# A change to a kernel

A Trainium2 kernel in raw Bass. Each change is traced through the code before it is run; then its result is given, and at the end why.

## The inputs

From the reference program:

~~~python
kernel_name = 'mk_xattn_ffn_d2_seqx_r4_0787e5'
~~~

The reference program's inputs, by name, type and shape:

~~~text
x: float32 [2, 1024, 256]
ctx_1024: float32 [2, 77, 256]
L0_xattn_Wq: float32 [256, 16, 64]
L0_xattn_Wk: float32 [256, 16, 64]
L0_xattn_Wv: float32 [256, 16, 64]
L0_xattn_scale_q: float32 [64]
L0_xattn_scale_k: float32 [64]
L0_xattn_Wo: float32 [16, 64, 256]
L0_xattn_bo: float32 [256]
L0_ffn_router_w: float32 [256, 8]
L0_ffn_w_in: float32 [8, 256, 256]
L0_ffn_b_in: float32 [8, 256]
L0_ffn_w_out: float32 [8, 256, 256]
L0_ffn_b_out: float32 [8, 256]
L1_xattn_W: float32 [256, 512]
L1_xattn_b: float32 [256]
L1_ffn_router_w: float32 [8, 256]
L1_ffn_router_b: float32 [8]
L1_ffn_w1: float32 [8, 1024, 256]
L1_ffn_b1: float32 [8, 1024]
L1_ffn_w2: float32 [8, 256, 1024]
L1_ffn_b2: float32 [8, 256]
~~~

## The kernel

This version passes the check below. Parts that the changes do not touch are left out, as marked.

~~~python
import math
from contextlib import ExitStack
import concourse.bass as bass
from concourse import mybir
F32, F16, I32, U32 = mybir.dt.float32, mybir.dt.float16, mybir.dt.int32, mybir.dt.uint32
ALU = mybir.AluOpType
ACT = mybir.ActivationFunctionType
AX = mybir.AxisListType
P = 128
RSQRT_SEED = 0x5F3759DF
def product(shape):
    r = 1
    for n in shape:
        r *= n
    return r
def carve(region, at, shape, dt):
    size = 2 if dt == F16 else 4
    end = at + product(shape) * size
    v = region[:, at // 4:(end + 3) // 4]
    if dt != F32:
        v = v.bitcast(dt)
    if len(shape) > 1:
        names = [f"d{n}" for n in range(len(shape))]
        v = v.rearrange(f"p ({' '.join(names)}) -> p {' '.join(names)}", **dict(zip(names[1:], shape[1:])))
    return v, end
class LayerNorm:
    def __init__(self, n, sem, region, at, ps, D, tiles):
        self.n, self.ps = n, ps
        self.full32, at = carve(region, at, [2, D], F32)
        self.rows, at = carve(region, at, [2, 2 * D], F16)
        self.xT, at = carve(region, at, [2, 2 * D // P, P], F16)
# ... lines 32 to 35 left out
        self.before = n // 2 * tiles
        self.hi = sem(f"ln{n}_hi")
        self.lo = sem(f"ln{n}_lo")
        self.tr = sem(f"ln{n}_transposed")
# ... lines 40 to 45 stand in the diff
    DC = D // P
    NT = T // P
    NB = 2
    L = ctx_t.shape[1] // NB
    DH = scale_q.shape[0]
    HE = wq.shape[1]
    NH = HE // DH
    NP = NH // 2
    PW = 2 * L
    NS = NH * L
    KC = math.ceil(NS / P)
# ... lines 57 to 63 stand in the diff
    PS = 1024.0
    LN_EPS, RMS_EPS = 1e-5, 1e-6
    CH = 1024
    NEG = -3.0e38
    VW_FIRST = 12
    VW_STEP = 4
    with ExitStack() as ctx:
        def sb(name, shape, dt):
            return ctx.enter_context(nc.sbuf_tensor(name, shape, dt))
        sems = {}
        def sem(name):
            if name not in sems:
                sems[name] = ctx.enter_context(nc.semaphore(name))
            return sems[name]
        W1R = sb("w1_region", [P, 16384], F32)
        W2R = sb("w2_region", [P, 16384], F32)
        WBR = sb("wb_region", [P, 8192], F32)
        X = sb("x_res", [P, NT, D], F32)
        SLR = sb("slot_region", [P, 4096], F32)
        STG = sb("staging", [P, 2, CH], F32)
        w1s, _ = carve(W1R, 0, [E * 2 * DC * H1], F16)
        w2s, _ = carve(W2R, 0, [E * 2 * (H1 // P) * D], F16)
        wb_in, at = carve(WBR, 0, [E * 2 * DC * H0], F16)
        wb_out, at = carve(WBR, at, [E * 2 * (H0 // P) * D], F16)
        PSUM = ctx.enter_context(nc.psum_tensor("banks", [P, 8, 512], F32))
        bank = [PSUM[:, i, :] for i in range(8)]
        def half(k, n):
            return bank[k][:, 256 * n:256 * n + 256].bitcast(F16).rearrange("p (a b) -> p a b", b=P)
        zt, at = carve(W1R, 0, [NP, NB, 2 * P + PW], F32)
        pb2, at = carve(W1R, at, [KC * P], F32)
        vwf, at = carve(W1R, at, [4, D], F32)
        onehot0, _ = carve(W1R, 32768, [2 * NT, P], F16)
        ln0 = LayerNorm(0, sem, W1R, at, half(0, 0), D, NT)
        ln1 = LayerNorm(1, sem, W1R, ln0.end, half(0, 1), D, NT)
        ctx_s, at = carve(W1R, ln1.end, [DC, NB * L], F32)
        cw2, at = carve(W1R, at, [DC, D], F32)
        cmb, at = carve(W1R, at, [DC, NB, P], F32)
        cmean, at = carve(W1R, at, [DC, NB], F32)
        cb_s, at = carve(W1R, at, [NB, D], F32)
        route0, _ = carve(W1R, ln1.end, [1600], F32)
        assert at <= 65536
        wk_s, at = carve(WBR, 0, [DC, HE], F32)
        wv_s, at = carve(WBR, at, [DC, HE], F32)
        wo_s, at = carve(WBR, at, [NP, D], F32)
        assert at <= 32768
        wq_h, at = carve(W2R, 0, [DC, HE], F16)
        wq_l, at = carve(W2R, at, [DC, HE], F16)
        kbh, at = carve(W2R, at, [NP, NB, 2, L], F16)
        kbl, at = carve(W2R, at, [NP, NB, 2, L], F16)
        vw, at = carve(W2R, at, [NB, KC, 2, D], F16)
        qsq, at = carve(W2R, at, [NP, P], F32)
        pb01, at = carve(W2R, at, [2, KC * P], F32)
        qh, at = carve(W2R, at, [NP, P], F16)
        ql, at = carve(W2R, at, [NP, P], F16)
        pth_at = at
        pth, at = carve(W2R, at, [KC, P], F16)
        ptl, at = carve(W2R, at, [KC, P], F16)
        bo_row, at = carve(W2R, at, [D], F32)
        ident_f, at = carve(W2R, at, [P], F32)
        heads2, at = carve(W2R, at, [P], F32)
# ... lines 124 to 126 left out
        k_tmp, _ = carve(W2R, pth_at, [2, NP * NB * L // 2], F32)
        ksq = pb[1][:, 0:NP * NB * L].rearrange("p (j c) -> p j c", j=NP)
        ident_h = sb("ident_h", [P, P], F16)
        before = sb("before", [P, P], F32)
        ones = sb("ones", [P, P], F32)
        first8 = sb("first8", [P, E], F32)
        iota_r = sb("iota_r", [P, P], F16)
        tokens = sb("tokens", [P, NT, 2], F32)
        ctx_bias = sb("ctx_bias", [P, NB, 2, D], F16)
        wc = sb("wc", [P, 2, DC, D], F16)
        rws = sb("rws", [P, 2, 2, DC, E], F16)
# ... lines 138 to 145 left out
        heads = sb("heads", [P, max(4 * NH, 2 * max(NSLOTS))], F32)
# ... lines 147 to 149 left out
        lg = sb("lg", [P, NT, E], F32)
        gates = sb("gates", [P, 2, NT], F32)
        slots = sb("slots", [P, NT, 2], U32)
# ... lines 153 to 161 stand in the diff
        chunks.append((cw1_t.rearrange("(c p) n -> p c n", p=P), wc[:, 0, :, :], wc[:, 1, :, :]))
        chunks.append((None, rws[:, 0, :, :, :].rearrange("p a b c -> p (a b c)"),
                       rws[:, 1, :, :, :].rearrange("p a b c -> p (a b c)")))
# ... lines 165 to 174 left out
        for store, src in ((w1s, w1_t), (w2s, w2_t)):
            v = store.rearrange("p (e s n) -> p e s n", s=2, n=per)
            for e in range(E):
                for part in range(per // CH):
                    c = slice(part * CH, (part + 1) * CH)
# ... lines 180 to 186 left out
        spare, _ = carve(W2R, (E - 2) * 2 * CH * 4, [2, CH], F32)
# ... lines 188 to 190 left out
        def staged(k):
            hi = chunks[k][1]
            v = raw(k)[:, 0:product(hi.shape[1:])]
            if len(hi.shape) == 3:
                v = v.rearrange("p (a b) -> p a b", a=hi.shape[1])
            return v
        moes = []
        for layer, (H, wa, wb, b_s) in enumerate(((H0, wb_in, wb_out, b_in0_s), (H1, w1s, w2s, b1_s))):
            m = Moe()
            m.H, m.HC, m.wa, m.wb, m.b = H, H // P, wa, wb, b_s
# ... lines 201 to 207 stand in the diff
                m.g, at = carve(W1R, 65536 - 8192, [2, m.HC, m.SW], F32)
                m.hh, at = carve(W1R, at, [2, m.HC, m.SW], F16)
                m.hl, at = carve(W1R, at, [2, m.HC, m.SW], F16)
                m.b2, _ = carve(W2R, 65536 - 8192, [E * D], F32)
            else:
                m.hh, at = carve(WBR, 0, [2, m.HC, m.SW], F16)
                m.hl, at = carve(WBR, at, [2, m.HC, m.SW], F16)
                m.g, at = carve(WBR, at, [2, m.HC, m.SW], F32)
                assert at <= 24576
                m.b2, _ = carve(WBR, 24576, [E * D], F32)
            moes.append(m)
        w_slot = STG[:, :, :].rearrange("p a b -> p (a b)").bitcast(F16).rearrange("p (s n) -> p s n", n=H1)
        NG_BUF = 3
        yg, at = carve(WBR, 0, [NG_BUF, 2, D], F32)
        ln2 = LayerNorm(2, sem, WBR, at, half(0, 0), D, NT)
# ... lines 223 to 231 stand in the diff
        GP = 4
        groups = [(a, min(a + GP, KC)) for a in range(0, KC, GP)]
        NG = len(groups)
# ... lines 235 to 242 left out
        LAST = slice(FULL * 6, NH)
        def slot_columns(m, j):
            return bank[7 * (j % 2)].bitcast(F16)[:, 0:2 * DC * m.SW].rearrange("p (c t) -> p c t", t=m.SW)
        def slot_banks(m, j):
            b = 5 if m.A == 2 else 5 + j % 2
            return PSUM[:, b:b + m.A, 0:D]
# ... lines 249 to 251 left out
        def made(layer, n):
            return layer * NSLOTS[0] + n
        def up_done(layer, n):
            return (sem("half_up"), 2 * n) if layer else (sem("slot_h"), n)
        def gathered(layer, j):
            k = j % moes[layer].RING
            first = TILES[0] * len(range(k, NSLOTS[0], moes[0].RING)) if layer and k < moes[0].RING else 0
            return sem(f"rows_gathered{k}"), 16 * (first + TILES[layer] * (j // moes[layer].RING + 1))
        block = ctx.enter_context(nc.Block())
        @block.sync
        def _(sp):
            def load(dst, src, name):
                sp.dma_start(dst, src).then_inc(sem(name), 16)
            def stage(k):
                if k in RINGED:
                    if k < RINGED.start + 2:
                        sp.wait_ge(sem("attn_done"), NT)
                    else:
                        sp.wait_ge(sem(f"chunk_lo{k % 2}"), k // 2 - 1)
                elif k >= 2:
                    sp.wait_ge(sem(f"chunk_lo{k % 2}"), k // 2)
                    if k == RINGED.stop:
                        sp.wait_ge(sem(f"chunk_lo{1 - k % 2}"), k // 2)
                loaded = sem(f"chunk_loaded{k % 4}")
                src = chunks[k][0]
                if src is None:
                    n = DC * E
                    for layer, w in enumerate((rw0, rw1_t)):
                        sp.dma_start(STG[:, k % 2, layer * n:(layer + 1) * n].rearrange("p (c e) -> p c e", c=DC),
# ... lines 281 to 283 left out
                dst = raw(k)[:, 0:product(src.shape[1:])]
                if len(src.shape) == 3:
                    dst = dst.rearrange("p (a b) -> p a b", a=src.shape[1])
                sp.dma_start(dst, src).then_inc(loaded, 16)
# ... lines 288 to 296 left out
            load(X[:, 0:q4, :], xv[:, 0:q4, :], "x_loaded0")
# ... lines 298 to 302 left out
            sp.wait_ge(sem("bo_zeroed"), 1)
            load(bo_row[NS % P:NS % P + 1, :], bo.rearrange("(o n) -> o n", o=1), "bo_loaded")
            for g in range(1, 4):
                load(X[:, g * q4:(g + 1) * q4, :], xv[:, g * q4:(g + 1) * q4, :], f"x_loaded{g}")
            for k in range(2, PRE):
                stage(k)
            load(b_in0_s[:, :], b_in0, "b_in0_loaded")
# ... lines 310 to 319 stand in the diff
                keep_rows(ln1, i)
                stage(PRE + 2 + i)
            yv = y_dram.rearrange("(j a p) d -> j p a d", a=TILES[0], p=P)
            def keep_y(j):
                sp.wait_ge(sem("y_ready"), j + 1)
                sp.dma_start(yv[j], moes[0].y[:, j % moes[0].YB]).then_inc(sem(f"y_kept0_{j % moes[0].YB}"), 16)
            for k in RINGED[0:2]:
                stage(k)
            sp.wait_ge(sem("routed"), 1)
            load(moes[0].b2, b_out0.partition_broadcast(P), "b2_loaded0")
            for j in range(NSLOTS[0] + 4):
# ... lines 331 to 335 left out
                    keep_y(j - 4)
            load(moes[1].b2, b2.partition_broadcast(P), "b2_loaded1")
            for i in range(NT):
# ... lines 339 to 350 stand in the diff
            chain = [0]
            def link(ins):
                chain[0] += 1
                ins.then_inc(sem("pool_chain"), 1)
                pool.wait_ge(sem("pool_chain"), chain[0])
# ... lines 356 to 368 left out
            for t in (ident_h[:, :], ident_f):
                link(g.memset(t, 0.0))
                link(g.affine_select(out=t, in_=t, compare_op=ALU.not_equal, fill=1.0, base=0,
                                     pattern=[[-1, P]], channel_multiplier=1))
            link(g.memset(ones[:, :], 1.0))
            link(g.affine_select(out=before[:, :], in_=ones[:, :], compare_op=ALU.is_gt, fill=0.0, base=0,
                                 pattern=[[1, P]], channel_multiplier=-1))
            link(g.iota(first8[:, :], pattern=[[-1, E]], base=E, channel_multiplier=0,
                        allow_small_or_imprecise_dtypes=True))
            link(g.iota(tokens[:, :, 0], pattern=[[P, NT]], base=1, channel_multiplier=1,
                        allow_small_or_imprecise_dtypes=True))
            link(g.iota(tokens[:, :, 1], pattern=[[-P, NT]], base=-1, channel_multiplier=-1,
                        allow_small_or_imprecise_dtypes=True))
            g.iota(iota_r[:, :], pattern=[[1, P]], base=0, channel_multiplier=0,
# ... lines 383 to 390 left out
            def rstd(o, i):
# ... lines 392 to 396 left out
                g.tensor_scalar(r[:, 1:2], mv[:, o.n, i % 2, 0:1], r[:, 0:1], -1.0, ALU.mult, ALU.mult).then_inc(o.rstd, 1)
            def rstd_both(a, b):
# ... lines 399 to 406 left out
                for o, i in ((ln2, a), (ln3, b)):
                    r = rv[:, o.n, i % 2, :]
                    g.tensor_scalar(r[:, 1:2], mv[:, o.n, i % 2, 0:1], r[:, 0:1], -1.0, ALU.mult, ALU.mult).then_inc(
# ... lines 410 to 416 left out
            def scale_scores(i):
                pool.wait_ge(sem("scores_shifted"), i + 1)
                g.tensor_tensor(p_rows(i), p_rows(i), rq[:, i % 2, :, None].to_broadcast([P, NH, L]),
                                ALU.mult).then_inc(sem("scores_scaled"), 1)
            def norm_weights(i):
                pool.wait_ge(sem("row_sums"), i + 1)
                g.tensor_tensor(p_rows(i), p_rows(i), rs[:, :, None].to_broadcast([P, NH, L]),
                                ALU.mult).then_inc(sem("weights_ready"), 1)
# ... lines 425 to 443 left out
            def number_tokens(layer):
                NQ = NQS[layer]
                at_q = routes[layer][:, 128:128 + NT * NQ].bitcast(F16).rearrange("p (n q) -> p n q", q=NQ)
                num = tokens[:, :, :].rearrange("p t c -> p (t c)")[:, :, None].to_broadcast([P, 2 * NT, NQ])
                pool.wait_ge(sem("tiles_hot"), layer + 1)
                g.tensor_tensor(at_q, at_q, num, ALU.mult).then_inc(sem("places"), 1)
            def gather_rows(layer, j):
# ... lines 451 to 460 stand in the diff
                number_tokens(layer)
                pool.wait_ge(sem("routed"), layer + 1)
# ... lines 463 to 468 stand in the diff
                    pool.wait_ge(sem("back_ready"), 1)
                for j in range(m.NSLOT + 3 * layer):
                    if j + m.AHEAD < m.NSLOT:
# ... lines 472 to 478 left out
                if layer == 0:
                    for b in range(m.YB):
                        pool.wait_ge(sem(f"y_kept0_{b}"), 16 * len(range(b, m.NSLOT, m.YB)))
            def gather_y(layer, i, ring):
                n = ring.shape[1]
                for c in range(2):
                    if i >= n:
                        pool.wait_ge(sem(f"y_used{layer}"), 2 * (i - n) + c + 1)
                    g.indirect_dma_start(
                        out=ring[:, i % n, c, :], out_offset=None, in_=y_dram,
                        in_offset=bass.IndirectOffsetOnAxis(ap=slots[:, i, c:c + 1], axis=0)).then_inc(
# ... lines 490 to 501 stand in the diff
                    gather_y(0, s, yg)
                if 0 <= s - 5 and s - 2 < NT:
                    rstd_both(s - 2, s - 5)
                elif 0 <= s - 5:
                    rstd(ln3, s - 5)
                elif 0 <= s - 2:
                    rstd(ln2, s - 2)
# ... lines 509 to 514 stand in the diff
            def split_hi(k):
                act.wait_ge(sem(f"chunk_loaded{k % 4}"), 16 * (k // 4 + 1))
                if chunks[k][0] is None:
                    act.wait_ge(sem("router_loaded"), 16)
                s_.activation(chunks[k][1], staged(k), ACT.Copy, scale=WS).then_inc(sem(f"chunk_hi{k % 2}"), 1)
                if k % 2 == 0 or k >= NCH - LATE:
                    act.wait_ge(sem(f"chunk_hi{k % 2}"), k // 2 + 1)
                    s_.activation(staged(k), staged(k), ACT.Copy, scale=WS).then_inc(sem("chunk_scaled"), 1)
            for j in range(NP):
                act.wait_ge(sem("k_done"), j + 1)
                s_.activation(ksq[:, j, :], bank[3 + j % 2][:, 0:NB * L], ACT.Square).then_inc(sem("k_sq"), 1)
# ... lines 526 to 528 left out
            for j in range(NP):
                act.wait_ge(sem("vt_done"), j + 1)
                for h in range(2):
                    rows = slice(h * DH, (h + 1) * DH)
                    s_.activation(zt[rows, j, :, P + h * L:P + (h + 1) * L], bank[1 + j % 2][rows, 0:NB * L].rearrange(
                        "p (b k) -> p b k", b=NB), ACT.Copy).then_inc(sem("vt_copied"), 1)
            def k_hi():
                act.wait_ge(sem("k_normed"), 1)
                act.wait_ge(sem("kb_zeroed"), 1)
                for h in range(2):
                    rows = slice(h * DH, (h + 1) * DH)
                    s_.activation(kbh[rows, :, :, h, :], kf[rows].rearrange("p j (b k) -> p j b k", b=NB),
                                  ACT.Copy).then_inc(sem("kb_hi"), 1)
            def vw_hi(n):
# ... lines 543 to 545 left out
                s_.activation(vwf[:, n % 4, :], bank[6 + n % 2][:, 0:D], ACT.Copy, scale=WS)
                s_.activation(vw[:, n // KC, n % KC, 0, :], bank[6 + n % 2][:, 0:D], ACT.Copy, scale=WS).then_inc(
                    sem("vw_hi"), 1)
            def norm(o, i):
# ... lines 550 to 553 left out
                s_.activation(o.full32[:, i % 2, :], X[:, i, :], ACT.Identity, bias=r[:, 1:2], scale=r[:, 0:1]).then_inc(
                    o.full, 1)
            def norm_hi(o, i):
                act.wait_ge(o.full, i + 1)
                if i >= 2:
                    act.wait_ge(o.tr, i - 1)
                    if o.n in (1, 3):
                        act.wait_ge(sem(f"rows_kept{o.n}_{i % 2}"), 16 * (i // 2))
                s_.activation(o.rows[:, i % 2, 0:D], o.full32[:, i % 2, :], ACT.Copy).then_inc(o.hi, 1)
            def columns(o, i, user, earlier=0):
# ... lines 564 to 566 left out
                s_.activation(o.xT[:, i % 2], o.ps, ACT.Copy).then_inc(o.cols, 1)
            def q_hi(i):
# ... lines 569 to 571 left out
                s_.activation(qh, q_ps, ACT.Copy).then_inc(sem("q_hi"), 1)
                if i >= 1:
                    act.wait_ge(sem("ssq_done"), i)
                s_.activation(qsq, q_ps, ACT.Square, scale=1.0 / WS).then_inc(sem("q_sq"), 1)
            def exp(i):
                act.wait_ge(sem("scores_scaled"), i + 1)
                v = pb[i % 3][:, 0:NS]
                s_.activation(v, v, ACT.Exp, scale=1.0 / (WS * WS)).then_inc(sem("exp_done"), 1)
            def pt_hi(i, n):
# ... lines 581 to 584 left out
                s_.activation(pth[:, a:b, :], bank[6 + (NG * i + n) % 2][:, 0:(b - a) * P].rearrange(
                    "p (c t) -> p c t", t=P), ACT.Copy).then_inc(sem("pt_hi"), 1)
# ... lines 587 to 619 left out
            def route(layer):
                act.wait_ge(sem("route_shift"), layer + 1)
                r = routes[layer]
                s_.activation(r[:, 0:NT * E], r[:, 0:NT * E], ACT.Exp).then_inc(sem("route_exp"), 1)
                s_.activation(r[:, 1152:1152 + NT], r[:, 1152:1152 + NT], ACT.Exp).then_inc(sem("route_exp"), 1)
            def gelu(layer, j):
                m = moes[layer]
                v = m.g[:, j % 2]
                act.wait_ge(sem("h_biased"), made(layer, j + 1))
                s_.activation(v, v, ACT.Gelu_apprx_tanh).then_inc(sem("gelu"), 1)
                act.wait_ge(sem("gelu"), made(layer, j + 1))
                if j >= 2:
                    act.wait_ge(sem("slot_y"), made(layer, j - 1))
                s_.activation(m.hh[:, j % 2], v, ACT.Copy).then_inc(sem("h_hi"), 1)
            route(0)
            act.wait_ge(sem("gates_ready"), 1)
            for s in range(NSLOTS[0] + 1):
                if s < NSLOTS[0] and PRE + A_CH + s < NCH - LATE:
                    split_hi(PRE + A_CH + s)
                if s >= 1:
                    gelu(0, s - 1)
            act.wait_ge(sem("y_ready"), made(0, NSLOTS[0]))
# ... lines 642 to 650 left out
                if 0 <= s - 3 < NT:
                    columns(ln2, s - 3, "linear_done")
                if 0 <= s - 6 < NT:
                    columns(ln3, s - 6, "logits_done", NT)
# ... lines 655 to 669 stand in the diff
            chain = [0]
            def link(ins):
                chain[0] += 1
                ins.then_inc(sem("dve_chain"), 1)
                dve.wait_ge(sem("dve_chain"), chain[0])
            dve.wait_ge(sem("scales_loaded"), 4 * 16)
            link(v.tensor_tensor(sks[:, 2:3], sks[:, 0:1], sks[:, 1:2], ALU.mult))
            link(v.tensor_scalar(sks[:, 3:4], sks[:, 2:3], WS / math.sqrt(DH), None, ALU.mult))
            dve.wait_ge(sem("ctx_loaded"), 16)
            link(v.tensor_reduce(cmean, ctx_s.rearrange("p c (b k) -> p c b k", b=NB), axis=AX.X, op=ALU.add))
            v.tensor_scalar(cmb, cmean[:, :, :, None].to_broadcast([P, DC, NB, P]), 1.0 / L, None,
                            ALU.mult).then_inc(sem("mean_ready"), 1)
            for j in range(NP):
# ... lines 683 to 685 left out
                v.tensor_scalar(ksq[:, j, :], bank[5][:, 0:NB * L], 1.0 / DH, RMS_EPS, ALU.mult, ALU.add).then_inc(
                    sem("k_ms"), 1)
            def stats(o, i):
                link(v.bn_stats(st6[:, o.n, :], X[:, i, :]))
# ... lines 690 to 699 left out
            for part in range(2):
                kp = kv[:, part * half_n:(part + 1) * half_n]
                link(v.tensor_scalar(y.bitcast(I32), kp.bitcast(I32), -0.5, float(RSQRT_SEED), ALU.mult, ALU.add))
                for n in range(3):
                    link(v.tensor_tensor(t, y, y, ALU.mult))
                    link(v.scalar_tensor_tensor(out=t, in0=t, scalar=-0.5, in1=kp, op0=ALU.mult, op1=ALU.mult))
                    link(v.scalar_tensor_tensor(out=y if n < 2 else kp, in0=t, scalar=1.5, in1=y, op0=ALU.add,
                                                op1=ALU.mult))
            v.scalar_tensor_tensor(out=pb[0][:, 0:NS], in0=pb[0][:, 0:NS], scalar=sks[:, 3:4], in1=kv,
                                   op0=ALU.mult, op1=ALU.mult).then_inc(sem("k_normed"), 1)
            for b in range(NB):
                dve.wait_ge(sem("mean_done"), b + 1)
                dve.wait_ge(sem("cb_loaded"), 32)
                v.tensor_tensor(cb_s[:, b, :], bank[3 + b][:, 0:D], cb_s[:, b, :], ALU.add).then_inc(
                    sem("ctx_bias_ready"), 1)
                dve.wait_ge(sem("ctx_bias_ready"), b + 1)
                link(v.tensor_scalar(ctx_bias[:, b, 0, :], cb_s[:, b, :], WS, None, ALU.mult))
                link(v.scalar_tensor_tensor(out=ctx_bias[:, b, 1, :], in0=cb_s[:, b, :], scalar=WS,
                                            in1=ctx_bias[:, b, 0, :], op0=ALU.mult, op1=ALU.subtract))
            def k_lo():
                for h in range(2):
                    dve.wait_ge(sem("kb_hi"), h + 1)
                    rows = slice(h * DH, (h + 1) * DH)
                    v.tensor_tensor(kbl[rows, :, :, h, :], kf[rows].rearrange("p j (b k) -> p j b k", b=NB),
                                    kbh[rows, :, :, h, :], ALU.subtract).then_inc(sem("kb_ready"), 1)
            def split_lo(k):
                dve.wait_ge(sem("chunk_hi1"), k // 2 + 1)
                v.scalar_tensor_tensor(out=chunks[k][2], in0=staged(k), scalar=WS, in1=chunks[k][1],
                                       op0=ALU.mult, op1=ALU.subtract).then_inc(sem("chunk_lo1"), 1)
# ... lines 729 to 732 left out
            def q_ms(i):
# ... lines 734 to 738 left out
                v.tensor_scalar(rq[:, i % 2, :], SSQ, 1.0 / DH, RMS_EPS, ALU.mult, ALU.add).then_inc(sem("q_ms"), 1)
# ... lines 740 to 755 left out
            def sums(i):
# ... lines 757 to 762 left out
                v.tensor_scalar(rs[:, :], rs[:, :], PS, None, ALU.mult).then_inc(sem("row_sums"), 1)
# ... lines 764 to 771 left out
            def add_attn(i):
                dve.wait_ge(sem("attn_done"), i + 1)
                dve.wait_ge(ln0.full, i + 1)
                v.scalar_tensor_tensor(out=X[:, i, :], in0=o_ps, scalar=1.0 / (WS * PS), in1=X[:, i, :],
                                       op0=ALU.mult, op1=ALU.add).then_inc(sem("attn_added"), 1)
                dve.wait_ge(sem("attn_added"), i + 1)
            def logits(layer, i):
                dve.wait_ge(sem("logits_done"), NT * layer + i + 1)
                if layer == 0:
                    v.tensor_scalar(lg[:, i, :], LOG[i % 2], 1.0 / WS, None, ALU.mult).then_inc(sem("logits_read"), 1)
                else:
                    if i == 0:
                        dve.wait_ge(sem("rb_loaded"), 16)
                    v.scalar_tensor_tensor(out=lg[:, i, :], in0=LOG1[i % 2], scalar=1.0 / WS, in1=rbb[:, :],
                                           op0=ALU.mult, op1=ALU.add).then_inc(sem("logits_read"), 1)
# ... lines 787 to 822 left out
            def route(layer):
                r = routes[layer]
                SW, NQ, NSLOT = moes[layer].SW, NQS[layer], NSLOTS[layer]
                def cut(n):
                    return r[:, n * P:n * P + NT * E]
                def te(a):
                    return a.rearrange("p (t e) -> p t e", e=E)
                def et(a):
                    return a.rearrange("p (e t) -> p e t", e=E)
                ex, m1, m2, best = cut(0), r[:, 1024:1024 + NT], r[:, 1152:1152 + NT], r[:, 1088:1088 + NT]
# ... lines 833 to 840 left out
                for c, m in enumerate((m1, m2)):
                    link(v.tensor_reduce(m, cur, axis=AX.X, op=ALU.max))
                    link(v.tensor_tensor(te(cand), cur, m[:, :, None].to_broadcast([P, NT, E]), ALU.is_equal))
                    link(v.tensor_tensor(te(cand), te(cand), f8, ALU.mult))
                    link(v.tensor_reduce(best, te(cand), axis=AX.X, op=ALU.max))
                    link(v.tensor_tensor(te(oh[c]), f8, best[:, :, None].to_broadcast([P, NT, E]), ALU.is_equal))
                    if c == 0:
                        link(v.scalar_tensor_tensor(out=te(masked), in0=te(oh[0]), scalar=NEG, in1=cur,
                                                    op0=ALU.mult, op1=ALU.add))
                        cur = te(masked)
                v.tensor_tensor(hot, oh[0], oh[1], ALU.add).then_inc(sem("hot"), 1)
                link(v.tensor_tensor(te(ex), lg[:, :, :], m1[:, :, None].to_broadcast([P, NT, E]), ALU.subtract))
                v.tensor_tensor(m2, m2, m1, ALU.subtract).then_inc(sem("route_shift"), 1)
# ... lines 854 to 856 left out
                link(v.tensor_tensor_scan(incl, ones[:, 0:NT * E], tot, 0.0, ALU.mult, ALU.add))
                ends = et(incl)[:, :, NT - 1]
                start, cnt, tiles, tend, base = (counts[:, 8 * k:8 * k + 8] for k in range(5))
# ... lines 860 to 863 left out
                link(v.tensor_scalar(ci, cnt, float(SW - 1), None, ALU.add))
                link(v.tensor_scalar(ci, ci, SW.bit_length() - 1, None, ALU.logical_shift_right))
                link(v.tensor_copy(tiles, ci))
                link(v.tensor_tensor_scan(tend, ones[:, 0:E], tiles, 0.0, ALU.mult, ALU.add))
                link(v.tensor_tensor(base, tend, tiles, ALU.subtract))
                link(v.scalar_tensor_tensor(out=base, in0=base, scalar=float(SW), in1=start, op0=ALU.mult,
                                            op1=ALU.subtract))
                link(v.tensor_tensor(masked, incl, tot, ALU.subtract))
                link(v.tensor_tensor(et(masked), et(masked), base[:, :, None].to_broadcast([P, E, NT]), ALU.add))
                pos = cand
                link(v.tensor_tensor(te(pos), bank[7][:, 256:256 + NT * E].rearrange("p (t e) -> p t e", e=E),
                                     masked.rearrange("p (e t) -> p t e", e=E), ALU.add))
                both = r[:, P:3 * P].rearrange("p (c n) -> p c n", c=2)
                link(v.tensor_tensor(both, both, pos[:, None, :].to_broadcast([P, 2, NT * E]), ALU.mult))
                link(v.tensor_reduce(hot[:, 0:2 * NT].rearrange("p (c t) -> p c t", c=2),
                                     both.rearrange("p c (t e) -> p c t e", e=E), axis=AX.X, op=ALU.add))
                link(v.tensor_copy(slots[:, :, :], hot[:, 0:2 * NT].rearrange("p (c t) -> p t c", c=2)))
                rr, qq = (r[:, k:k + 2 * NT] for k in (1280, 1312))
                sv = slots[:, :, :].rearrange("p t c -> p (t c)")
                link(v.tensor_scalar(hot[:, 0:2 * NT].bitcast(U32), sv, P - 1, None, ALU.bitwise_and))
# ... lines 884 to 892 stand in the diff
                                    rr[:, n, None].to_broadcast([P, NT, P]), ALU.is_equal).then_inc(sem("rows_hot"), 1)
                ge_e = r[:, 1376:1376 + NSLOT * (E - 1)].rearrange("p (s e) -> p s e", e=E - 1)
                link(v.tensor_tensor(ge_e, iota_r[:, 0:NSLOT, None].to_broadcast([P, NSLOT, E - 1]),
                                     tend[:, None, 0:E - 1].to_broadcast([P, NSLOT, E - 1]), ALU.is_ge))
                es = r[:, 1376 + NSLOT * (E - 1):1376 + NSLOT * E]
                link(v.tensor_reduce(es, ge_e, axis=AX.X, op=ALU.add))
                link(v.tensor_copy(expert[:, 0, 0:NSLOT], es))
                link(v.tensor_scalar(expert[:, 1, 0:NSLOT], es, float(2 * DC * moes[layer].H), None, ALU.mult))
                dve.wait_ge(sem("tokens_done"), layer + 1)
                sign, which = (r[:, k:k + NQ] for k in (1344, 1408))
                link(v.tensor_scalar(sign, bank[6][:, 0:NQ], 0.0, -2.0, ALU.is_lt, ALU.mult))
                link(v.scalar_tensor_tensor(out=which, in0=sign, scalar=1.0, in1=bank[6][:, 0:NQ], op0=ALU.add,
                                            op1=ALU.mult))
# ... lines 906 to 926 stand in the diff
            def slot_weights(j, a):
                m = moes[1]
                if j >= 1:
                    dve.wait_ge(sem("half_up"), 2 * (j - 1) + a + 1)
                half = slice(a * m.H // 2, (a + 1) * m.H // 2)
                src = m.wa[:, bass.ds(expert_of[j] * (2 * DC * m.H), 2 * DC * m.H)].rearrange("p (s n) -> p s n", n=m.H)
                v.tensor_copy(w_slot[:, :, half], src[:, :, half]).then_inc(sem("slot_weights"), 1)
            def slot_bias(layer, j):
                m = moes[layer]
                dve.wait_ge(*up_done(layer, j + 1))
                if j >= 2:
                    dve.wait_ge(sem("h_lo"), made(layer, j - 1))
                bias = m.b[:, bass.ds(expert_of[j] * m.HC, m.HC)]
                v.scalar_tensor_tensor(out=m.g[:, j % 2], in0=hidden(m, j), scalar=1.0 / WS,
                                       in1=bias[:, :, None].to_broadcast([P, m.HC, m.SW]),
                                       op0=ALU.mult, op1=ALU.add).then_inc(sem("h_biased"), 1)
            def slot_lo(layer, j):
                m = moes[layer]
                dve.wait_ge(sem("h_hi"), made(layer, j + 1))
                v.tensor_tensor(m.hl[:, j % 2], m.g[:, j % 2], m.hh[:, j % 2], ALU.subtract).then_inc(sem("h_lo"), 1)
            def slot_out(layer, j):
# ... lines 948 to 954 stand in the diff
                                       op0=ALU.mult, op1=ALU.add).then_inc(sem("y_ready"), 1)
            expert_of = {}
            def slots_of_first():
                dve.wait_ge(sem("b_in0_loaded"), 16)
                dve.wait_ge(sem("b2_loaded0"), 16)
                n = NSLOTS[0]
                for s in range(n + LAG + 2):
                    if 0 <= s - LAG - 2 < n:
                        slot_out(0, s - LAG - 2)
                    if s < n:
                        slot_cols(0, s)
# ... lines 966 to 968 left out
                    if 0 <= s - LAG < n:
                        slot_lo(0, s - LAG)
# ... lines 971 to 973 left out
            def slots_of_last():
# ... lines 975 to 978 left out
                n = NSLOTS[1]
                for s in range(-1, n + LAG + 1):
                    if s + 1 < n:
                        slot_cols(1, s + 1)
# ... lines 983 to 985 left out
                    if 0 <= s < n:
                        slot_bias(1, s)
                    if 0 <= s - LAG - 1 < n:
# ... lines 989 to 1000 stand in the diff
                v.scalar_tensor_tensor(out=X[:, i, :], in0=c_ps[i % 2], scalar=1.0 / WS, in1=X[:, i, :],
                                       op0=ALU.mult, op1=ALU.add).then_inc(sem("linear_added"), 1)
            route(0)
# ... lines 1004 to 1008 left out
            for s in range(NT + 9):
                a, b = s - 2, s - 5
                if 0 <= a < NT:
                    dve.wait_ge(sem(f"y_gathered0_{a % NG_BUF}"), 32 * (a // NG_BUF + 1))
                    v.scalar_tensor_tensor(out=X[:, a, :], in0=yg[:, a % NG_BUF, 0, :], scalar=gates[:, 0, a:a + 1],
                                           in1=X[:, a, :], op0=ALU.mult, op1=ALU.add).then_inc(sem("y_used0"), 1)
                if 0 <= b < NT:
                    add_linear(b)
                if 0 <= a < NT:
                    dve.wait_ge(sem("y_used0"), 2 * a + 1)
                    v.scalar_tensor_tensor(out=X[:, a, :], in0=yg[:, a % NG_BUF, 1, :], scalar=gates[:, 1, a:a + 1],
                                           in1=X[:, a, :], op0=ALU.mult, op1=ALU.add).then_inc(sem("y_used0"), 1)
                if 0 <= b < NT:
                    dve.wait_ge(sem("linear_added"), b + 1)
                    stat_b = mark(v.bn_stats(st6[:, ln3.n, :], X[:, b, :]))
                if 0 <= a < NT:
                    dve.wait_ge(sem("y_used0"), 2 * a + 2)
                    stat_a = mark(v.bn_stats(st6[:, ln2.n, :], X[:, a, :]))
# ... lines 1027 to 1045 left out
                    norm_lo(ln2, s - 3)
                if 0 <= s - 6 < NT:
                    norm_lo(ln3, s - 6)
                if 0 <= s - 9 < NT:
# ... lines 1050 to 1059 stand in the diff
            def mm(o, a, b, start, stop):
                return t.matmul(o, a, b, start=start, stop=stop)
            def three(o, ah, al, bh, bl, first, last):
                mm(o, ah, bh, first, False)
# ... lines 1064 to 1112 left out
            def transposed(o, i):
# ... lines 1114 to 1116 left out
                for c in range(2 * DC):
                    last = t.transpose(o.ps[:, c, :], o.rows[:, i % 2, c * P:(c + 1) * P], ident_h[:, :])
# ... lines 1119 to 1218 left out
            def route(layer):
# ... lines 1220 to 1226 left out
                NQ = NQS[layer]
# ... lines 1228 to 1235 left out
            def slot_tr(layer, j):
                m = moes[layer]
                pe.wait_ge(*gathered(layer, j))
                if j >= 2:
                    pe.wait_ge(sem("slot_cols"), made(layer, j - 1))
# ... lines 1241 to 1245 left out
                last.then_inc(sem("slot_tr"), 1)
            def slot_up_first(j):
# ... lines 1248 to 1250 left out
                pe.wait_ge(sem("slot_cols"), j + 1)
# ... lines 1252 to 1260 left out
            def slot_up_last(j):
                m = moes[1]
                pe.wait_ge(sem("slot_cols"), made(1, j + 1))
                if j >= 2:
                    pe.wait_ge(sem("h_biased"), made(1, j - 1))
# ... lines 1266 to 1274 left out
            def slot_down(layer, j):
# ... lines 1276 to 1278 left out
                pe.wait_ge(sem("h_lo"), made(layer, j + 1))
                if j >= 3 - m.A:
                    pe.wait_ge(sem("y_ready"), made(layer, j - 2 + m.A))
# ... lines 1282 to 1307 left out
            def linear(i):
                pe.wait_ge(ln2.cols, i + 1)
                if i >= 2:
                    pe.wait_ge(sem("linear_added"), i - 1)
# ... lines 1312 to 1330 left out
def kernel(**inputs):
# ... lines 1332 to 1335 left out
    D = a["x"].shape[-1]
    P_ = 128
    E = a["L0_ffn_b_in"].shape[0]
    def per_part(b):
        return b.reshape(E, -1, P_).transpose(2, 0, 1).reshape(P_, -1)
    def by_partition(w, n=1):
        w = w.reshape(E // n, n, -1, P_, w.shape[-1]).transpose(0, 3, 1, 2, 4)
        return w.reshape(E // n, P_, -1)
    arrays = {
        "x": a["x"].reshape(-1, D),
        "ctx_t": a["ctx_1024"].reshape(-1, D).T,
        "wq": a["L0_xattn_Wq"].reshape(D, -1),
        "wk": a["L0_xattn_Wk"].reshape(D, -1),
        "wv": a["L0_xattn_Wv"].reshape(D, -1),
        "scale_q": a["L0_xattn_scale_q"],
        "scale_k": a["L0_xattn_scale_k"],
        "wo": a["L0_xattn_Wo"].reshape(-1, D),
# ... lines 1353 to 1357 left out
        "b_out0": a["L0_ffn_b_out"].reshape(-1),
        "cw1_t": a["L1_xattn_W"][:, :D].T,
        "cw2_t": a["L1_xattn_W"][:, D:].T,
        "cb": a["L1_xattn_b"],
        "rw1_t": a["L1_ffn_router_w"].T,
# ... lines 1363 to 1365 left out
        "w2_t": by_partition(a["L1_ffn_w2"].transpose(0, 2, 1)),
        "b2": a["L1_ffn_b2"].reshape(-1),
    }
# ... lines 1369 to 1375 stand in the diff
~~~

## The check

Each version is built for the chip and then run in the instruction-level simulator with its race detector on. The run must end, and the outputs must be finite and agree with the reference within bounds. A version can fail by a data race, a semaphore race, a deadlock, NaN or inf, wrong values, a read of memory that it has not written, or a refusal by the build. The simulator fills memory that was never written with NaN and refuses most reads of bytes that still belong to an earlier tile.

## Change 1, to the kernel above

~~~diff
--- before.py
+++ after.py
@@ -40,6 +40,8 @@
         self.cols = sem(f"ln{n}_columns")
 class Moe:
     pass
+def slots_of_tiles(rows, experts, tiles):
+    return (rows + experts * (tiles * P - 1)) // (tiles * P)
 def build(nc, x, ctx_t, wq, wk, wv, scale_q, scale_k, wo, bo, rw0, w_in0, b_in0, w_out0, b_out0,
           cw1_t, cw2_t, cb, rw1_t, rb1, w1_t, b1, w2_t, b2, out):
     T, D = x.shape
@@ -57,7 +59,7 @@
     E = rw0.shape[1]
     H0, H1 = b_in0.shape[1] * P // E, b1.shape[1] * P // E
     TILES = (2, 1)
-    NSLOTS = [(2 * T + E * (a * P - 1)) // (a * P) for a in TILES]
+    NSLOTS = [slots_of_tiles(2 * T, E, a) for a in TILES]
     NQS = [a * n for a, n in zip(TILES, NSLOTS)]
     LAG = 2
     WS = 64.0
@@ -153,9 +155,10 @@
         index = sb("index", [P, max(NQS)], U32)
         back = lg[:, :, :].rearrange("p t e -> p (t e)")[:, 0:NQS[1]].bitcast(U32)
         expert = heads[:, 0:2 * max(NSLOTS)].bitcast(I32).rearrange("p (a s) -> p a s", a=2)
-        rows_dram = nc.dram_tensor("normed_rows", [T, 2 * D], F16).ap()
+        ROW1 = 2 * D + 4
+        rows_dram = [nc.dram_tensor("normed_rows", [T, 2 * D], F16).ap(),
+                     nc.dram_tensor("gated_rows", [T, ROW1], F16).ap()]
         y_dram = nc.dram_tensor("sorted_y", [NQS[0] * P, D], F32).ap()
-        y_token = nc.dram_tensor("token_y", [2 * (T + 1) + NQS[1] * P, D], F32).ap()
         chunks = []
         for dc in range(DC):
             chunks.append((wq[dc * P:(dc + 1) * P, :], wq_h[:, dc, :], wq_l[:, dc, :]))
@@ -201,7 +204,7 @@
             m.A, m.NSLOT, m.NQ = TILES[layer], NSLOTS[layer], NQS[layer]
             m.SW = m.A * P
             m.RING, m.AHEAD, m.YB = ((3, 2, 3), (8, 4, 4))[layer]
-            m.rows, at = carve(SLR, 0, [m.RING, m.A, 2 * D], F16)
+            m.rows, at = carve(SLR, 0, [m.RING, m.A, (2 * D, ROW1)[layer]], F16)
             m.xT, at = carve(SLR, at, [2, 2 * DC, m.SW], F16)
             m.y, at = carve(SLR, at, [m.YB, m.A, D], F32)
             if layer == 0:
@@ -223,9 +226,10 @@
         ln3 = LayerNorm(3, sem, WBR, ln2.end, half(1, 0), D, NT)
         onehot1, at = carve(SLR, 0, [2 * NT, P], F16)
         route1, at = carve(SLR, at, [1700], F32)
+        second, at = carve(SLR, at, [NQS[1]], F32)
+        slot_gates, at = carve(SLR, at, [NQS[1]], F32)
         assert ln3.end <= 24576 and at <= 16384
-        yg1, _ = carve(W1R, 0, [NT, 2, D], F32)
-        last_groups = [range(0, 1), range(1, 4), range(4, 8), range(8, 12), range(12, 15), range(15, NT)]
+        token_gates = gates[:, :, :].rearrange("p c t -> p (c t)").rearrange("p (t c) -> p t c", c=2)
         behind = route1[:, 1040:1040 + NQS[1]]
         routes = [route0, route1]
         onehots = [onehot0, onehot1]
@@ -310,10 +314,10 @@
             load(b1_s[:, :], b1, "b1_loaded")
             load(rbb[:, :], rb1.partition_broadcast(P), "rb_loaded")
             sp.wait_ge(sem("vw_done"), NB * KC)
-            rows_v = rows_dram.rearrange("(t p) d -> t p d", p=P)
+            rows_v = [r.rearrange("(t p) d -> t p d", p=P) for r in rows_dram]
             def keep_rows(o, i):
                 sp.wait_ge(o.lo, i + 1)
-                sp.dma_start(rows_v[i], o.rows[:, i % 2, :]).then_inc(sem(f"rows_kept{o.n}_{i % 2}"), 16)
+                sp.dma_start(rows_v[o.n // 2][i, :, 0:2 * D], o.rows[:, i % 2, :]).then_inc(sem(f"rows_kept{o.n}_{i % 2}"), 16)
             stage(PRE)
             stage(PRE + 1)
             for i in range(NT):
@@ -339,12 +343,13 @@
                 keep_rows(ln3, i)
             for k in range(NCH - LATE + 2, NCH):
                 stage(k)
-            ov = out.rearrange("(t p) d -> p t d", p=P)
-            for group in last_groups:
-                t = slice(group.start, group.stop)
-                sp.wait_ge(sem("y_used1"), 2 * group.stop)
-                sp.dma_start(ov[:, t, :], X[:, t, :]).then_inc(sem("out_stored"), 16)
-            sp.wait_ge(sem("out_stored"), 16 * len(last_groups))
+            ov = out[1:T + 1, :].rearrange("(t p) d -> p t d", p=P)
+            sp.wait_ge(sem("linear_added"), NT)
+            for t in (slice(0, NT // 2), slice(NT // 2, NT)):
+                sp.dma_start(ov[:, t, :], X[:, t, :]).then_inc(sem("residual_out"), 16)
+            sp.wait_ge(sem("gates_ready"), 2)
+            sp.dma_start(rows_v[1][:, :, 2 * D:ROW1].rearrange("t p k -> p t k"),
+                         token_gates.bitcast(F16)).then_inc(sem("gates_kept"), 16)
         @block.gpsimd
         def _(pool):
             g = nc.gpsimd
@@ -451,10 +456,10 @@
                 m = moes[layer]
                 for a in range(m.A):
                     if j >= m.RING:
-                        pool.wait_ge(sem("slot_tr"), made(layer, j - m.RING + 1))
+                        pool.wait_ge(sem("slot_cols" if layer else "slot_tr"), made(layer, j - m.RING + 1))
                     q = m.A * j + a
                     g.indirect_dma_start(
-                        out=m.rows[:, j % m.RING, a, :], out_offset=None, in_=rows_dram,
+                        out=m.rows[:, j % m.RING, a, :], out_offset=None, in_=rows_dram[layer],
                         in_offset=bass.IndirectOffsetOnAxis(ap=index[:, q:q + 1], axis=0)).then_inc(
                         gathered(layer, j)[0], 16)
             def slot_rows(layer):
@@ -463,6 +468,8 @@
                 for b in range(2):
                     pool.wait_ge(sem(f"rows_kept{1 + 2 * layer}_{b}"), 16 * (NT // 2))
                 m = moes[layer]
+                if layer == 1:
+                    pool.wait_ge(sem("gates_kept"), 16)
                 for j in range(m.AHEAD):
                     gather_rows(layer, j)
                 if layer == 1:
@@ -490,12 +497,16 @@
                         sem(f"y_gathered{layer}_{i % n}"), 16)
             def scatter_y(j):
                 m = moes[1]
-                pool.wait_ge(sem("y_ready"), made(1, j + 1))
+                pool.wait_ge(sem("y_gated"), j + 1)
+                if j == 0:
+                    pool.wait_ge(sem("residual_out"), 2 * 16)
+                else:
+                    pool.wait_ge(sem("y_scattered"), 16 * j)
                 g.indirect_dma_start(
-                    out=y_token, out_offset=bass.IndirectOffsetOnAxis(ap=back[:, j:j + 1], axis=0),
-                    in_=m.y[:, j % m.YB, 0, :], in_offset=None).then_inc(sem(f"y_kept1_{j % m.YB}"), 16)
+                    out=out, out_offset=bass.IndirectOffsetOnAxis(ap=back[:, j:j + 1], axis=0),
+                    in_=m.y[:, j % m.YB, 0, :], in_offset=None, compute_op=ALU.add).then_inc(sem("y_scattered"), 16)
             slot_rows(0)
-            g.iota(behind, pattern=[[P, NQS[1]]], base=2 * (T + 1), channel_multiplier=1,
+            g.iota(behind, pattern=[[P, NQS[1]]], base=T + 1, channel_multiplier=1,
                    allow_small_or_imprecise_dtypes=True).then_inc(sem("behind_ready"), 1)
             for s in range(NT + 5):
                 if s < NT:
@@ -509,6 +520,7 @@
             for k in range(NCH - LATE, NCH):
                 split_lo(k)
             slot_rows(1)
+            pool.wait_ge(sem("y_scattered"), 16 * NSLOTS[1])
         @block.scalar
         def _(act):
             s_ = nc.scalar
@@ -655,15 +667,17 @@
             for k in range(NCH - LATE, NCH):
                 split_hi(k)
             route(1)
-            for j in range(NSLOTS[1]):
-                gelu(1, j)
-            for b in range(moes[1].YB):
-                act.wait_ge(sem(f"y_kept1_{b}"), 16 * len(range(b, NSLOTS[1], moes[1].YB)))
-            yv = y_token[2:2 * (T + 1), :].rearrange("(t p c) d -> p t (c d)", p=P, c=2)
-            for n, group in enumerate(last_groups):
-                t = slice(group.start, group.stop)
-                act.dma_start(yg1[:, t, :, :].rearrange("p t c d -> p t (c d)"), yv[:, t, :]).then_inc(
-                    sem(f"y_gathered1_{n}"), 16)
+            def gate(j):
+                m = moes[1]
+                act.wait_ge(sem("y_ready"), made(1, j + 1))
+                v = m.y[:, j % m.YB, 0, :]
+                s_.activation(v, v, ACT.Copy, scale=slot_gates[:, j:j + 1]).then_inc(sem("y_gated"), 1)
+            n = NSLOTS[1]
+            for j in range(n + LAG + 1):
+                if j < n:
+                    gelu(1, j)
+                if j >= LAG + 1:
+                    gate(j - LAG - 1)
         @block.vector
         def _(dve):
             v = nc.vector
@@ -884,9 +898,22 @@
                 link(v.tensor_scalar(tot[:, 0:2 * NT].bitcast(U32), sv, P.bit_length() - 1, None, ALU.logical_shift_right))
                 link(v.tensor_copy(rr, hot[:, 0:2 * NT].bitcast(U32)))
                 link(v.tensor_copy(qq, tot[:, 0:2 * NT].bitcast(U32)))
+                def gate_tokens(layer):
+                    dve.wait_ge(sem("route_exp"), 2 * layer + 2)
+                    link(v.tensor_reduce(best, te(ex), axis=AX.X, op=ALU.add))
+                    if layer == 0:
+                        link(v.reciprocal(gates[:, 0, :], best))
+                        v.tensor_tensor(gates[:, 1, :], gates[:, 0, :], m2, ALU.mult).then_inc(sem("gates_ready"), 1)
+                    else:
+                        link(v.reciprocal(token_gates[:, :, 0], best))
+                        v.scalar_tensor_tensor(out=token_gates[:, :, 1], in0=m2, scalar=-1.0, in1=token_gates[:, :, 0],
+                                               op0=ALU.add, op1=ALU.mult).then_inc(sem("gates_ready"), 1)
+                    dve.wait_ge(sem("gates_ready"), layer + 1)
                 at_q = r[:, 128:128 + NT * NQ].bitcast(F16).rearrange("p (n q) -> p n q", q=NQ)
                 v.tensor_tensor(at_q, iota_r[:, None, 0:NQ].to_broadcast([P, 2 * NT, NQ]),
                                 qq[:, :, None].to_broadcast([P, 2 * NT, NQ]), ALU.is_equal).then_inc(sem("tiles_hot"), 1)
+                if layer == 1:
+                    gate_tokens(layer)
                 for half in range(2):
                     n = slice(half * NT, (half + 1) * NT)
                     v.tensor_tensor(onehots[layer][:, n, :], iota_r[:, None, :].to_broadcast([P, NT, P]),
@@ -906,21 +933,21 @@
                 v.tensor_scalar(index[:, 0:NQ], which, -1.0, 0.0, ALU.add, ALU.max).then_inc(sem("routed"), 1)
                 if layer == 1:
                     dve.wait_ge(sem("behind_ready"), 1)
-                    link(v.scalar_tensor_tensor(out=sign, in0=sign, scalar=-0.5, in1=which, op0=ALU.mult, op1=ALU.add))
-                    link(v.tensor_tensor(sign, sign, which, ALU.add))
-                    link(v.scalar_tensor_tensor(out=which, in0=which, scalar=0.0, in1=behind, op0=ALU.is_equal,
+                    v.tensor_scalar(second, sign, -0.5, None, ALU.mult)
+                    link(v.scalar_tensor_tensor(out=sign, in0=which, scalar=0.0, in1=behind, op0=ALU.is_equal,
                                                 op1=ALU.mult))
                     v.tensor_tensor(back, sign, which, ALU.add).then_inc(sem("back_ready"), 1)
-                dve.wait_ge(sem("route_exp"), 2 * layer + 2)
-                link(v.tensor_reduce(best, te(ex), axis=AX.X, op=ALU.add))
-                link(v.reciprocal(gates[:, 0, :], best))
-                v.tensor_tensor(gates[:, 1, :], gates[:, 0, :], m2, ALU.mult).then_inc(sem("gates_ready"), 1)
-                dve.wait_ge(sem("gates_ready"), layer + 1)
+                else:
+                    gate_tokens(layer)
             def slot_cols(layer, j):
                 m = moes[layer]
                 dve.wait_ge(sem("slot_tr"), made(layer, j + 1))
                 if j >= 2:
                     dve.wait_ge(*up_done(layer, j - 1))
+                if layer == 1:
+                    pair = m.rows[:, j % m.RING, 0, 2 * D:ROW1].bitcast(F32)
+                    v.scalar_tensor_tensor(out=slot_gates[:, j:j + 1], in0=pair[:, 1:2], scalar=second[:, j:j + 1],
+                                           in1=pair[:, 0:1], op0=ALU.mult, op1=ALU.add)
                 v.tensor_copy(m.xT[:, j % 2], slot_columns(m, j)).then_inc(sem("slot_cols"), 1)
             def expert_at(j):
                 expert_of[j] = dve.value_load(expert[0:1, 0, j:j + 1], min_val=0, max_val=E - 1)
@@ -948,7 +975,10 @@
                 m = moes[layer]
                 dve.wait_ge(sem("slot_y"), made(layer, j + 1))
                 if j >= m.YB:
-                    dve.wait_ge(sem(f"y_kept{layer}_{j % m.YB}"), 16 * (j // m.YB))
+                    if layer == 0:
+                        dve.wait_ge(sem(f"y_kept0_{j % m.YB}"), 16 * (j // m.YB))
+                    else:
+                        dve.wait_ge(sem("y_scattered"), 16 * (j - m.YB + 1))
                 b2 = m.b2[:, bass.ds(expert_of[j] * D, D)]
                 v.scalar_tensor_tensor(out=m.y[:, j % m.YB], in0=slot_banks(m, j), scalar=1.0 / WS,
                                        in1=b2[:, None, :].to_broadcast([P, m.A, D]),
@@ -989,12 +1019,6 @@
                         slot_out(1, s - LAG - 1)
                     if 0 <= s - 1 < n:
                         slot_lo(1, s - 1)
-            def combine(i):
-                for c in range(2):
-                    if c:
-                        dve.wait_ge(sem("y_used1"), 2 * i + 1)
-                    v.scalar_tensor_tensor(out=X[:, i, :], in0=yg1[:, i, c, :], scalar=gates[:, c, i:i + 1],
-                                           in1=X[:, i, :], op0=ALU.mult, op1=ALU.add).then_inc(sem("y_used1"), 1)
             def add_linear(i):
                 dve.wait_ge(ln2.full, i + 1)
                 dve.wait_ge(sem("linear_done"), i + 1)
@@ -1050,10 +1074,6 @@
                     logits(1, s - 9)
             route(1)
             slots_of_last()
-            for n, group in enumerate(last_groups):
-                dve.wait_ge(sem(f"y_gathered1_{n}"), 16)
-                for i in group:
-                    combine(i)
         @block.tensor
         def _(pe):
             t = nc.tensor
@@ -1369,7 +1389,9 @@
     arrays = {k: np.ascontiguousarray(v) for k, v in arrays.items()}
     nc = bacc.Bacc("TRN2", target_bir_lowering=False, num_devices=1)
     args = [nc.dram_tensor(k, v.shape, mybir.dt.from_np(v.dtype), kind="ExternalInput").ap() for k, v in arrays.items()]
-    out = nc.dram_tensor("out", arrays["x"].shape, F32, kind="ExternalOutput").ap()
+    T = arrays["x"].shape[0]
+    rows = 1 + T + slots_of_tiles(2 * T, E, 1) * P
+    out = nc.dram_tensor("out", (rows, D), F32, kind="ExternalOutput").ap()
     build(nc, *args, out)
     r = run_bass_kernel_spmd(nc, [arrays], core_ids=[0])
-    return r.results[0]["out"].reshape(a["x"].shape)
+    return r.results[0]["out"][1:T + 1].reshape(a["x"].shape)
~~~

### Trace

1. Hunks in order.
- `slots_of_tiles` factors out the NSLOTS formula.
- `rows_dram` becomes two DRAM tensors, the second with pitch ROW1. `y_token` goes.
- Layer 1 `m.rows` widens to ROW1.
- `second` and `slot_gates` are carved after `route1`. `yg1` and `last_groups` go, and `token_gates` is a view of `gates`.
- `keep_rows` picks a DRAM tensor by `o.n // 2`.
- SP writes the residual into `out[1:T+1]` (`residual_out`) and the gates into `rows_v[1]` (`gates_kept`).
- Layer 1 gathers wait on `slot_cols` instead of `slot_tr`, and on `gates_kept`.
- `scatter_y` accumulates into `out` (`y_gated`, `y_scattered`). The base of `behind` becomes T+1, and the pool gets a tail wait.
- ACT gains `gate(j)` and loses the y gather.
- DVE gets `gate_tokens`, moved earlier for layer 1. `second`, `back`, `slot_gates` and the `slot_out` wait change, and `combine` goes.
- `kernel()` sizes `out` with extra rows and slices the result.

2. Sizes. `half` holds 512 F16 = 2·DC·128, so DC=2 and D=256. The `last_groups` ranges end at 15..NT and `cut(n)` steps by P=NT·E, which gives NT=16, E=8, T=2048. NSLOTS[1]=(4096+8·127)//128=39 and NSLOTS[0]=6136//256=23. ROW1=516.

3. Does SLR (16384 B) still fit? Layer 1: rows 8·516·2=8256, xT 2·4·128·2=2048 to 10304, y 4·256·4=4096 to 14400. Route side: onehot1 8192, route1 6800 to 14992, `second` 156 to 15148, `slot_gates` 156 to 15304. Both fit. `second` and `slot_gates` lie above the layer 1 buffers and stay intact during the slots.

4. Ring slot 7 of rows now spans bytes 7224..8256, while `ex` of route1 starts at 8192. Can a gather destroy `ex` before its sum? `gate_tokens(1)` reads `te(ex)` before the onehots are built, and gathers wait for `routed` 2, which comes later on DVE. `gate_tokens` also waits for `gates_ready` 2. This closes. `m2` at floats 1152..1168 is outside `at_q` (128..752), so its early read is sound too.

5. Who last used the bytes of `second` (14992..15148)? Layer 0's y buffer 2 occupied 14336..16384 and was read by the `y_kept0` DMAs. The pool waits for all of them before the `behind` iota, and DVE waits for `behind_ready` just before `v.tensor_scalar(second, sign, -0.5, ...)`. Ordered.

6. That instruction has no `link`, and the next one overwrites `sign`. The hazard is write-after-read on one engine. The Trainium skill's Vector page says the next op does not start until the pipe empties, and warns only that this does not secure a read-after-write. The next op reads `which`, not `second`. `second` is first read in `slot_cols(1, 0)`, after a linked op and the `slot_tr` wait. No stale value follows.

7. Gate arithmetic. `sign` is -2 for a negative number, so `second` is 1 there and 0 otherwise. `token_gates[:, :, 0]`=1/sum and `[..., 1]`=(m2-1)/sum. `slot_gates` = pair[1]·second + pair[0], which is g0, or g0+(g1-g0)=g1. Correct. A padding slot has `which`=0, index 0 and `second`=0, so its gate is token 0's g0, which is finite.

8. Gate transport. `token_gates.bitcast(F16)` is [P,16,4], and the destination `2 * D:ROW1` rearranged is [P,16,4]. The byte offset in a row is 1024 of pitch 1032, and ring slots start at multiples of 1032, so the F32 view of `pair` is 4-byte aligned. SP writes after `gates_ready` 2, and the pool waits for `gates_kept` 16 and both `rows_kept3` semaphores. DVE reads `pair` after `slot_tr`, and PE's `slot_tr` waits for `gathered`. The chain holds.

9. Could a gather overwrite `pair` before DVE reads it? For j=8 the pool waits for `slot_cols` at made(1,1). That increment sits on the copy issued after the gate op on the same in-order engine, so the read is finished.

10. Order of y buffer use. `slot_out(j)` increments `y_ready`, `gate(j)` waits for made(1,j+1) and rescales in place, and `scatter_y(j)` waits for `y_gated` j+1. For j=4 `slot_out` waits for `y_scattered` 16·1, for j=20 16·17, for j=38 16·35. Scatter j waits for 16·j before issue, so only one is in flight and no partial count can satisfy a wait. `slot_gates` column j was written before the `slot_cols` increment, which precedes `y_ready`.

11. Deadlock? ACT does `gelu(j)` and then `gate(j-3)`. DVE at s=j does `slot_bias(j)`, then `slot_out(j-3)`, which needs scatter j-7, i.e. gate j-7, already passed by ACT after `gelu(j-4)`. At the end, j=39..41 run only gates 36..38. The call site of `scatter_y` is left out; the loop length NSLOT+3 fits a lag of 3, with rows gathered four ahead. SP's `gates_ready` 2 wait depends on DVE and on ACT's `route(1)`, neither of which waits for `gates_kept` first. No cycle is visible.

12. Residual: SP waits for `linear_added` NT=16, which is the last write to X, and the pool waits for `residual_out` 32 before scatter 0. Tokens map to row token+1, matching `out[1:T + 1]`. The Trainium skill's DMA page warns of lost additions for repeated destinations in one DMA and for accumulates in flight together. A slot tile belongs to one expert and a token's two choices are different experts, so real rows are unique within a tile. Padding rows get unique `behind` values, and step 10 serialises the scatters.

13. Bounds: the largest `behind` is 2049+38·128+127=7040. `out` has 1+2048+39·128=7041 rows. In bounds.

14. What do the padding rows hold before the add? 39·128=4992 slot rows carry 4096 token entries, so 896 entries are padding and go to rows 2049 and up. The only other writer of `out` is `ov`, rows 1..2048. Before the change the padding was a plain write into `y_token`, which needed no prior contents. Now `compute_op=ALU.add` reads the destination, as the DMA page says of an accumulate. No memset or DMA writes those rows first, so under the stated NaN fill each sum is NaN. Row 0 of `out` is not written at all.

15. Does the host slice close this? `[1:T+1]` drops the NaN rows from the returned array, so the compared values are right. It does not remove the read of unwritten DRAM or the NaN in the declared output tensor. An output buffer that starts at zero would close it, and no printed line sets one.

16. ACT `Copy` with a [P,1] scale operand on SBUF fits the Scalar page's per-partition scale. The accumulate is issued from GpSimd, as required.

17. Weighing: ordering, space, gate values, bounds and uniqueness all close. The one open access is the accumulate onto never-written tail rows of `out`, met on every schedule with at least 896 entries. By the stated fill rule it yields NaN in the output tensor. The remaining doubt is whether the output buffer starts at zero or only the slice is examined. The forecast is NaN, held with moderate confidence.

Verdict before the run: it produces NaN or inf (chance of passing: 45 in 100).

### Result

The version produced NaN or inf.

~~~text
NonfiniteError: gates has 132 nan elements, 1.611328125%
~~~

## Trying a fix

The message names `gates`: 132 elements are 1.611328125% of 8192. The tensor holds P·2·NT = 128·2·16 = 4096 F32 values, so 8192 is its count as F16. Only `token_gates.bitcast(F16)` in the `gates_kept` DMA gives that view. The gates may be finite, yet the low half of an F32 word can have all five F16 exponent bits set and reads as NaN. The change set this off by sending F32 values under an F16 dtype. The gather from `gated_rows` repeats the slip. A repair must move these bytes as F32 throughout. Normed F16 pairs stay finite in that view, since an F32 exponent of all ones needs a nonfinite upper F16. Separately, the accumulate reads tail rows of `out` that nothing wrote (step 14), so they and row 0 need finite contents first.

~~~diff
--- before.py
+++ after.py
@@ -158,5 +158,5 @@
         ROW1 = 2 * D + 4
         rows_dram = [nc.dram_tensor("normed_rows", [T, 2 * D], F16).ap(),
-                     nc.dram_tensor("gated_rows", [T, ROW1], F16).ap()]
+                     nc.dram_tensor("gated_rows", [T, ROW1 // 2], F32).ap()]
         y_dram = nc.dram_tensor("sorted_y", [NQS[0] * P, D], F32).ap()
         chunks = []
@@ -318,5 +318,9 @@
             def keep_rows(o, i):
                 sp.wait_ge(o.lo, i + 1)
-                sp.dma_start(rows_v[o.n // 2][i, :, 0:2 * D], o.rows[:, i % 2, :]).then_inc(sem(f"rows_kept{o.n}_{i % 2}"), 16)
+                kept = o.rows[:, i % 2, :]
+                if o.n // 2 == 1:
+                    kept = kept.bitcast(F32)
+                sp.dma_start(rows_v[o.n // 2][i, :, 0:kept.shape[-1]], kept).then_inc(
+                    sem(f"rows_kept{o.n}_{i % 2}"), 16)
             stage(PRE)
             stage(PRE + 1)
@@ -348,7 +352,12 @@
             for t in (slice(0, NT // 2), slice(NT // 2, NT)):
                 sp.dma_start(ov[:, t, :], X[:, t, :]).then_inc(sem("residual_out"), 16)
+            pads = out[T + 1:T + 1 + NQS[1] * P, :].rearrange("(t p) d -> p t d", p=P)
+            for lo in range(0, NQS[1], NT):
+                up = min(lo + NT, NQS[1])
+                sp.dma_start(pads[:, lo:up, :], X[:, 0:up - lo, :]).then_inc(sem("residual_out"), 16)
+            sp.dma_start(out[0:1, :], X[0:1, 0, :]).then_inc(sem("residual_out"), 16)
             sp.wait_ge(sem("gates_ready"), 2)
-            sp.dma_start(rows_v[1][:, :, 2 * D:ROW1].rearrange("t p k -> p t k"),
-                         token_gates.bitcast(F16)).then_inc(sem("gates_kept"), 16)
+            sp.dma_start(rows_v[1][:, :, D:ROW1 // 2].rearrange("t p k -> p t k"),
+                         token_gates).then_inc(sem("gates_kept"), 16)
         @block.gpsimd
         def _(pool):
@@ -459,6 +468,9 @@
                         pool.wait_ge(sem("slot_cols" if layer else "slot_tr"), made(layer, j - m.RING + 1))
                     q = m.A * j + a
+                    row = m.rows[:, j % m.RING, a, :]
+                    if layer == 1:
+                        row = row.bitcast(F32)
                     g.indirect_dma_start(
-                        out=m.rows[:, j % m.RING, a, :], out_offset=None, in_=rows_dram[layer],
+                        out=row, out_offset=None, in_=rows_dram[layer],
                         in_offset=bass.IndirectOffsetOnAxis(ap=index[:, q:q + 1], axis=0)).then_inc(
                         gathered(layer, j)[0], 16)
@@ -500,5 +512,5 @@
                 pool.wait_ge(sem("y_gated"), j + 1)
                 if j == 0:
-                    pool.wait_ge(sem("residual_out"), 2 * 16)
+                    pool.wait_ge(sem("residual_out"), 16 * (3 + len(range(0, NQS[1], NT))))
                 else:
                     pool.wait_ge(sem("y_scattered"), 16 * j)
~~~

Every transfer of `gated_rows` now has 4-byte elements on both sides, 258 per row, with the same bytes and pitch. The gates are read as the F32 values they are. The tail takes three writes of 16, 16 and 7 tiles from the finished X, row 0 one more; with the two residual writes the pool's wait is 6·16 = 96. Remaining risks are the bitcast views in the DMAs and a hidden fault in the left-out `scatter_y` call. Chance of passing: 80 in 100.

The patched version failed with a data race.

~~~text
RaceCondition: Single-core race (core 0)
WRITE(slot_region) without proper synchronization with prior op READ(slot_region) which is DVE instruction #802, but this WRITE is only synchronized with DVE instructions through #800.
Prior Instruction I-5263 : DVE TensorScalarPtr wait:S[behind_ready]>=1 out=[dt.float32@slot_region_set+3748:[[4096, 128], [1, 39]]] in=[dt.float32@slot_region_set+3392:[[4096, 128], [1, 39]], -0.5] op0=AluOpType.mult reverse0=False op1=AluOpType.bypass reverse1=False apply_transpose=False is_tensor_scalar_addr=False is_scalar_tensor_tensor=False is_tensor_tensor_scan=False negate_second_output=False 
[cut]
~~~

### A second try, on top of the first

The run names no nonfinite value: the first fault no longer shows, and a data race stands instead. The prior instruction I-5263 is `v.tensor_scalar(second, sign, -0.5, None, ALU.mult)`: its wait is `behind_ready`, it reads 39 floats at 3392, which is `sign` (route1 starts at 2048, plus 1344), and writes `second` at 3748. It is DVE instruction #802, while the later write is synchronised only through #800. The message is cut before the write's own row; by the code it is the next op, which writes `sign`. Change 1 issued the first op without `link`, so nothing on DVE waited for its read to end. Step 6 called that harmless. A repair must supply a completion wait between the two. A `link` does so and also completes `second` before `slot_cols` reads it.

~~~diff
--- before.py
+++ after.py
@@ -946,5 +946,5 @@
                 if layer == 1:
                     dve.wait_ge(sem("behind_ready"), 1)
-                    v.tensor_scalar(second, sign, -0.5, None, ALU.mult)
+                    link(v.tensor_scalar(second, sign, -0.5, None, ALU.mult))
                     link(v.scalar_tensor_tensor(out=sign, in0=which, scalar=0.0, in1=behind, op0=ALU.is_equal,
                                                 op1=ALU.mult))
~~~

`link` raises `dve_chain` and its count together, so no other wait shifts, and the overwrite of `sign` now follows the finished read. The other unlinked op of the change writes `slot_gates`; the copy behind it touches none of its bytes, and `slot_cols` and `y_ready` rise only later on the same engine. What remains is a race or value fault in the last slots or the accumulating scatters, which this race may have hidden. Chance of passing: 80 in 100.

The patched version passed the check.

The pass confirms the 4-byte views and `link` together; it was not run on a chip. The views quiet the check on unchanged bytes, while `link` supplies missing order. Nothing of the change is given up. The tail and row 0 writes are not proven. "A repair must move these bytes as F32 throughout" is too strong, since 4-byte integers carry them too. "they and row 0 need finite contents first" does not follow for row 0, which no scatter touches, and is not shown for the tail rows. "A repair must supply a completion wait between the two" is too strong as well: a next op that writes its result to other free bytes, with its reader changed to match, would also leave nothing to order.

## Why change 1 failed

The gates themselves are finite F32; only their halves are not finite as F16. The 4096 low words are mantissa bits, and about one pattern in 32 has an all-ones F16 exponent, so about 128 NaNs are expected. The checker judges data by the dtype through which the DMA views it; that rule is inferred from the message. Before the change the F16 table held only normed rows, and the gates stayed in SBUF as F32.

On a chip, the DMA page ties a cast to differing source and destination dtypes and calls the default op a memcpy. F16 to F16 would therefore move the bits intact, and DVE reads them back with `bitcast(F32)`: only the checker objects.

The second fault has another rule: a compute op that overwrites what an earlier compute op on the same engine reads needs a wait for that read or an explicit drain, and issue order is not one. The old code had `link` on both ops before `back` that wrote `sign`.

The trace in hindsight. The outcome was reached by a wrong cause. Steps 14, 15 and 17 decided it.

Step 14, "under the stated NaN fill each sum is NaN", and step 15, "the NaN in the declared output tensor", do not bear on this message, which names `gates`. Whether the accumulate onto unwritten rows would also fail is not shown: the patched version writes those rows first.

Step 8, "The chain holds", checked order and alignment but not the F16 view, and there the fault lay.

Step 6, "warns only", is false. The Vector page also says that a next op that is not held starts earlier, so the write-after-read on `sign` was open, and the run after the first try reported it as a race. Step 17, "ordering, space, gate values, bounds and uniqueness all close", fails with it.

Step 11 rested on a left-out `scatter_y` call.

To carry over. When a change packs F32 data into an F16 buffer for a DMA, check the dtype that each DMA views it through: this simulator's finiteness check can take mantissa halves for NaN though the copied bits are sound. Check too that a compute op which overwrites an earlier compute op's input on the same engine waits for it or stands behind an explicit drain.
